# A change to a kernel

A Trainium2 kernel in raw Bass. Each change is traced through the code before it is run; then its result is given, and at the end why.

## The inputs

From the reference program:

~~~python
kernel_name = 'mk_vit_tower_cls_d1_tok_img768_r4_34ed23'
~~~

The reference program's inputs, by name, type and shape:

~~~text
x: float32 [16, 128, 128, 3]
cls_tok: float32 [1, 1, 192]
L0_tok_W: float32 [768, 192]
L0_tok_b: float32 [192]
L0_attn_Wq: float32 [12, 192, 16]
L0_attn_Wk: float32 [12, 192, 16]
L0_attn_Wv: float32 [12, 192, 16]
L0_attn_bq: float32 [12, 16]
L0_attn_bk: float32 [12, 16]
L0_attn_bv: float32 [12, 16]
L0_attn_Wo: float32 [192, 192]
L0_attn_bo: float32 [192]
L0_ffn_slot_params: float32 [192, 8, 4]
L0_ffn_scale: float32 []
L0_ffn_W_down: float32 [8, 192, 24]
L0_ffn_b_down: float32 [8, 24]
L0_ffn_W_up: float32 [8, 24, 192]
L0_ffn_b_up: float32 [8, 192]
~~~

## The kernel

This version passes the check below. Parts that the changes do not touch are left out, as marked.

~~~python
from contextlib import ExitStack
import concourse.bass as bass
from concourse import mybir
F32 = mybir.dt.float32
BF16 = mybir.dt.bfloat16
ALU = mybir.AluOpType
ACT = mybir.ActivationFunctionType
AX = mybir.AxisListType
B, NPATCH, D, PIX = 16, 64, 192, 768
HEADS, HD = 12, 16
TOK = NPATCH + 1
EXPERTS, SLOTS, HID = 8, 4, 24
NS = EXPERTS * SLOTS
PAIRS = B // 2
KC = 2
DC = D // KC
PC = PIX // 128
HC = HEADS // KC
HP = HEADS // 2
HPC = HP // KC
VW = 2 * HD + 2
QW = 32
NG = EXPERTS // 4
GROUPS = B // 4
EARLY_IMAGES = B - 4
ACT_HEADS = 3
SM_SCALE = HD ** -0.5
LN_EPS = 1e-5
L2_EPS = 1e-6
MASKED = -1e30
FIELDS_A = [("cls", D), ("btok", D), ("bo", D), ("bv", D), ("bq", KC), ("bk", KC), ("scale", 1)]
FIELDS_B = [("wq", KC * D), ("wk", KC * D), ("wv", KC * D)]
FIELDS_C = [("wo", KC * D), ("slots", KC * NS), ("wdown", KC * EXPERTS * QW), ("wup", NG * D), ("bdown", NG), ("bup", D)]
def width(fields):
    return sum(n for _, n in fields)
def offsets(fields):
    at, out = 0, {}
    for name, n in fields:
        out[name] = (at, n)
        at += n
    return out
def vit_tower_kernel(nc, xt, wtok, pack_a, pack_b, pack_c, out_tok, out_cls):
    with ExitStack() as ctx:
        def sb(name, shape, dt=F32):
            return ctx.enter_context(nc.sbuf_tensor(name, shape, dt))
        def sem(name):
            return ctx.enter_context(nc.semaphore(name))
        ident = sb("ident", [128, 128])
# ... lines 49 to 54 left out
        powers = sb("powers", [128, 3])
        halves = sb("halves", [DC, KC, SLOTS])
        wt = sb("wt", [128, PC, D])
        pa = sb("pa", [128, width(FIELDS_A)])
        pb = sb("pb", [DC, width(FIELDS_B)])
        pc = sb("pc", [128, width(FIELDS_C)])
        def field(name):
            for tile, fields in ((pa, FIELDS_A), (pb, FIELDS_B), (pc, FIELDS_C)):
                if name in offsets(fields):
                    a, n = offsets(fields)[name]
                    return tile[:, a:a + n]
        cls_in, b_tok, b_o, b_v = field("cls"), field("btok"), field("bo"), field("bv")
        b_q, b_k, slot_scale = field("bq"), field("bk"), field("scale")
        w_q = field("wq").rearrange("p (k n) -> p k n", k=KC)
        w_k = field("wk").rearrange("p (k n) -> p k n", k=KC)
# ... lines 70 to 104 left out
        xn_last = sb("xn_last", [128, D])
# ... lines 106 to 139 left out
        cc_sum = sb("cc_sum", [64, 1])
        cc_inv = sb("cc_inv", [64, 1])
        cc = sb("cc", [64, 4, NS])
        cls_comb_t = sb("cls_comb_t", [128, GROUPS, B])
        cls_out = sb("cls_out", [B, D])
        idle = sb("idle", [128, 2 * 128], BF16)
        table = sb("table", [128, 1])
        bank = [ctx.enter_context(nc.psum_tensor(f"bank{i}", [128, 512], F32)) for i in (4, 5, 6, 7)]
        s_ps = ctx.enter_context(nc.psum_tensor("s_ps", [128, KC, 512], F32))
        pt_ps = ctx.enter_context(nc.psum_tensor("pt_ps", [128, 2, 512], F32))
        qx_ps, kl_ps, vm_ps, o_ps = bank
        cls_ps = pt_ps[:, 0, :]
        cls_end_ps = s_ps[:, 1, :]
        tok_first_ps, tok_second_ps = vm_ps, s_ps[:, 0, :]
        hid_ps = s_ps[:, 0, :]
        ys_bank = [s_ps[:, 1, :], pt_ps[:, 0, :], pt_ps[:, 1, :], vm_ps]
        y_bank = [o_ps, pt_ps[:, 0, :], pt_ps[:, 1, :]]
        yc_ps = s_ps[:, 1, :]
        last_context_ps = pt_ps[:, 0, :]
        in_next, in_a, in_b, in_c = (sem(n) for n in ("in_next", "in_a", "in_b", "in_c"))
        in_first, in_wt = [sem("in_first_0"), sem("in_first_1")], [sem("in_wt_0"), sem("in_wt_1")]
        const_a, hidden_zero, slot_step, cls_step = (sem(n) for n in ("const_a", "hidden_zero", "slot_step", "cls_step"))
        idle_ready, cls_values, cls_bo, cls_xn_col, slot_inv_ready = (sem(n) for n in (
            "idle_ready", "cls_values", "cls_bo", "cls_xn_col", "slot_inv_ready"))
        (tok_done, ln1t_done, qk_done, v_done, s_done, pta_done, ptb_done, pv_done, ot_done, wo_done, xnt_done,
         ll_done, dc_done, xx_done) = (sem(n) for n in (
             "tok_done", "ln1t_done", "qk_done", "v_done", "s_done", "pta_done", "ptb_done", "pv_done", "ot_done",
             "wo_done", "xnt_done", "ll_done", "dc_done", "xx_done"))
        (h_ready, hbo_ready, ln1_step, ln1t_ready, q_ready, k_ready, km_act_ready, km_dve_ready, v_ready, smax_ready, ssub_ready,
         probs_ready, pta_ready, ptb_ready, pinv_ready, ctx_ready, ctxt_ready, h1_ready, ln2_step, xnt_ready,
         cmax_ready, cexp_ready, cinv_ready, comb_ready, dmax_ready, dexp_ready, dinv_ready, disp_ready,
         dcls_ready, dispt_ready, combt_ready, slots_ready) = (sem(n) for n in (
# ... lines 172 to 175 left out
             "comb_ready", "dmax_ready", "dexp_ready", "dinv_ready", "disp_ready", "dcls_ready", "dispt_ready",
             "combt_ready", "slots_ready"))
        passed = sem("passed")
        hid_done, hid_ready, ys_done, ys_ready, y_done, y_ready, yc_done, yc_ready, out_sp, out_act = (sem(n) for n in (
            "hid_done", "hid_ready", "ys_done", "ys_ready", "y_done", "y_ready", "yc_done", "yc_ready",
            "out_sp", "out_act"))
        SLOT_STEPS = 10
        WAIT_INPUTS, WAIT_EMBEDDING, WAIT_NORM1, WAIT_KEYS, WAIT_NORM2, WAIT_SOFTMAX, WAIT_GELU, WAIT_BIAS = (
            12, 0, 8, 0, 13, 0, 12, 6)
        IDENT, POWERS, HEAD_MASK, CAUSAL, CLS_HEADS, SLOT_MASK, CONSTANTS = 2, 5, 8, 12, 15, 18, 23
        LN1_STEPS, LN2_STEPS = 5, 7
        names = ("stats mean var_eps rstd ln ln_turned ln_t v_ps v v_heads v_turned v_t wo_ps h".split()
                 + [f"norm2_{i}" for i in range(1, LN2_STEPS)]
                 + "xn xn_turned xn_t logits max exp inv comb comb_turned comb_t".split())
        CLS = {name: i + 1 for i, name in enumerate(names)}
        def has(eng, s, n):
            if not isinstance(n, int) or n > 0:
                eng.wait_ge(s, n)
        def settled(eng):
            eng.sem_inc(passed, 1)
        def capped(n):
            return min(n, PAIRS) if isinstance(n, int) else n
        def all_slots(eng, run):
            def peeled(first, end):
                for t in range(first, end):
                    run(t, lambda k: 0 <= t + k < PAIRS)
            peeled(1, 2)
            with eng.Fori(2, PAIRS - 2) as t:
                run(t, lambda k: True)
            peeled(PAIRS - 2, PAIRS - 1)
        PC_PARTS = [slice(0, PC // 2), slice(PC // 2, PC)]
        block = ctx.enter_context(nc.Block())
        @block.sync
        def _(sp):
            for i, part in enumerate(PC_PARTS):
                sp.dma_start(wt[:, part, :], wtok[:, part, :]).then_inc(in_wt[i], 16)
            sp.dma_start(xt_next[:, :, :], xt[1]).then_inc(in_next, 16)
            sp.dma_start(pb[:, :], pack_b).then_inc(in_b, 16)
            sp.dma_start(pc[:, :], pack_c).then_inc(in_c, 16)
            with sp.Fori(2, PAIRS) as p:
                sp.wait_ge(tok_done, p)
                sp.dma_start(xt_next[:, :, :], xt[p]).then_inc(in_next, 16)
            for first, end in ((0, 3), (3, PAIRS - 2), (PAIRS - 1, PAIRS)):
                sp.wait_ge(y_ready, end)
                sp.dma_start(out_tok[:, first:end, :], h_all[:, first:end, :]).then_inc(out_sp, 16)
            sp.wait_ge(yc_ready, 1)
            sp.dma_start(out_cls, cls_out[:, :]).then_inc(out_sp, 16)
            sp.wait_ge(out_sp, 16 * 4)
        @block.gpsimd
        def _(pool):
            made = [0]
            def then(instruction):
                made[0] += 1
                instruction.then_inc(const_a, 1)
                pool.wait_ge(const_a, made[0])
            def keep(tile, compare, fill, base, pattern, channel):
                then(pool.affine_select(out=tile, in_=tile, compare_op=compare, fill=fill, base=base,
                                        pattern=pattern, channel_multiplier=channel))
# ... lines 234 to 257 left out
            def power(dst, src, exponents, step, n):
                pool.wait_ge(step, n)
                pool.tensor_tensor(dst, src, exponents, ALU.pow).then_inc(step, 1)
            def norm1_power(p):
                power(ln1_rstd[:, 1:2], ln1_rstd[:, 0:1], powers[:, 0:1], ln1_step, LN1_STEPS * p + 3)
            def residual(p):
                pool.wait_ge(h_ready, p + 1)
                pool.tensor_tensor(h_all[:, p, :], h_tok[:, :], b_o, ALU.add).then_inc(hbo_ready, 1)
            def norm2_powers(p):
                power(ln2_s[:, 2:4], ln2_s[:, 0:2], powers[:, 1:3], ln2_step, LN2_STEPS * p + 3)
            def cls_share(p):
                pool.wait_ge(disp_ready, p + 1)
                has(pool, xx_done, p)
                settled(pool)
                pool.tensor_scalar(disp_cls[:, :], ident[0:64, 0:64], disp[:, 128:129], None,
                                   ALU.mult).then_inc(dcls_ready, 1)
            def slot(t, there):
                norm2_powers(t - 1)
                if there(2):
                    norm1_power(t + 2)
                    residual(t + 2)
                cls_share(t - 1)
            pool.wait_ge(in_a, 16)
            norm1_power(0)
            power(c_rstd[:, 1:2], c_rstd[:, 0:1], powers[0:64, 0:1], cls_step, CLS["var_eps"])
            residual(0)
            norm1_power(1)
            residual(1)
            late_masks()
            power(slot_ss[:, :, :], slot_ss[:, :, :], halves[:, :, :], slot_step, 6)
            power(c2_s[:, 2:4], c2_s[:, 0:2], powers[0:64, 1:3], cls_step, CLS["norm2_3"])
            norm1_power(2)
# ... lines 290 to 296 left out
        def _(pe):
            mm, tr = pe.matmul, pe.transpose
            def two_transposes(dst, src, rows):
                for kc in range(KC):
                    last = tr(dst[0:DC, kc * rows:(kc + 1) * rows], src[0:rows, kc * DC:(kc + 1) * DC],
                              ident[0:rows, 0:rows])
                return last
            def two_chunks(dst, lhs, rhs, first=True):
                for kc in range(KC):
                    last = mm(dst, lhs(kc), rhs(kc), start=first and kc == 0, stop=kc == KC - 1)
                return last
            def keep_clock(n, bank):
                for _ in range(n):
                    mm(bank[:, 0:2 * 128], idle[:, 0:128], idle[:, :], start=True, stop=True)
            def cls_part(result):
                if result == "ln_turned":
                    pe.wait_ge(cls_step, CLS["ln"])
                    two_transposes(cls_ps, cls_ln, 64).then_inc(cls_step, 1)
                if result == "v_ps":
                    pe.wait_ge(cls_step, CLS["ln_t"])
                    two_chunks(cls_ps[0:64, 0:D], lambda k: cls_ln_t[:, k, :], lambda k: w_v[:, k, :])\
                        .then_inc(cls_step, 1)
                if result == "v_turned":
                    pe.wait_ge(cls_step, CLS["v_heads"])
                    two_transposes(cls_ps, cls_v, 64).then_inc(cls_step, 1)
                if result == "wo_ps":
                    pe.wait_ge(in_c, 16)
                    pe.wait_ge(cls_step, CLS["v_t"])
                    two_chunks(cls_ps[0:64, 0:D], lambda k: cls_v_t[:, k, :], lambda k: w_o[:, k, :])\
                        .then_inc(cls_step, 1)
                if result == "xn_turned":
                    pe.wait_ge(cls_step, CLS["xn"])
                    pe.wait_ge(q_ready, 2)
                    two_transposes(qx_ps, cls_xn, 64).then_inc(cls_step, 1)
                if result == "logits":
                    two_chunks(cls_end_ps[0:64, 0:NS], lambda k: cls_xn_t[:, k, :], lambda k: slot_dirs[:, k, 0, :])\
                        .then_inc(cls_step, 1)
                if result == "comb_turned":
                    pe.wait_ge(cls_step, CLS["comb"])
                    tr(cls_end_ps[:, 0:64], cc[:, :, :].rearrange("p b s -> p (b s)"), ident[0:64, 0:64])\
                        .then_inc(cls_step, 1)
            def queries_and_keys(p):
                pe.wait_ge(ln1t_ready, p + 1)
                has(pe, combt_ready, p - 2)
                has(pe, dispt_ready, p - 2)
                has(pe, ctxt_ready, p - 1)
                for m in range(KC):
                    q_rhs = lambda k: ln1_t[:, k, :, 1:TOK]
                    k_rhs = lambda k: ln1_t[:, k, :, :]
                    two_chunks(qx_ps[0:DC, m * 128:(m + 1) * 128], lambda k: w_q[:, k, m * DC:(m + 1) * DC], q_rhs)
                    last = two_chunks(kl_ps[0:DC, m * 2 * TOK:(m + 1) * 2 * TOK],
                                      lambda k: w_k[:, k, m * DC:(m + 1) * DC], k_rhs)
                last.then_inc(qk_done, 1)
            def embedding(p, bank, first=False):
                if not first:
                    pe.wait_ge(in_next, 16 * p)
                has(pe, slots_ready, p - 3)
                has(pe, v_ready, p - 1)
                x = xt_first if first else xt_next
                for c in range(PC):
                    for i, part in enumerate(PC_PARTS):
                        if first and c == part.start:
                            pe.wait_ge(in_wt[i], 16)
                            pe.wait_ge(in_first[i], 16)
                    last = mm(bank[:, 0:D], x[:, c, :], wt[:, c, :], start=c == 0, stop=c == PC - 1)
                last.then_inc(tok_done, 1)
            def values(p):
                has(pe, h_ready, capped(p + 2))
                two_chunks(vm_ps[0:64, 0:D], lambda k: ln1_t[:, k, 0, 1:TOK], lambda k: w_v[:, k, :])
                two_chunks(vm_ps[64:128, 0:D], lambda k: ln1_t[:, k, 1, 1:TOK], lambda k: w_v[:, k, :])\
                    .then_inc(v_done, 1)
            def scores(p, m, early):
                if m == 0:
                    if early and p == 0:
                        pe.wait_ge(const_a, CAUSAL)
                    pe.wait_ge(q_ready, p + 1)
                    pe.wait_ge(km_act_ready, p + 1)
                    pe.wait_ge(km_dve_ready, p + 1)
                has(pe, ssub_ready, KC * (p - 1) + m + 1)
                dst = s_ps[:, m, 0:HC * TOK]
                mm(dst, ident_b[:, :], causal[:, :, :].rearrange("p h j -> p (h j)"), start=True, stop=False,
                   skip_group_check=True)
                for b in range(2):
                    last = mm(s_ps[64 * b:64 * b + 64, m, 0:HC * TOK], q_t[:, m, 64 * b:64 * b + 64],
                              k_heads[:, m, b, :, :].rearrange("d h j -> d (h j)"), start=False, stop=True,
                              skip_group_check=True)
                last.then_inc(s_done, 1)
# ... lines 384 to 409 left out
            def turn_context(p, bank):
                pe.wait_ge(ctx_ready, p + 1)
                if bank is not last_context_ps:
                    has(pe, cexp_ready, p)
                    has(pe, dexp_ready, p)
                two_transposes(bank, ctx_n, 128).then_inc(ot_done, 1)
            def turn_norm1(p):
                pe.wait_ge(ln1_step, LN1_STEPS * (p + 1))
                has(pe, ctx_ready, p - 1)
                two_transposes(o_ps, ln1, 128).then_inc(ln1t_done, 1)
            def projection(p):
                pe.wait_ge(ctxt_ready, p + 1)
                has(pe, ln1t_ready, capped(p + 3))
                two_chunks(o_ps[:, 0:D], lambda k: ctx_t[:, k, :], lambda k: w_o[:, k, :]).then_inc(wo_done, 1)
            def turn_norm2(p, tokens):
                pe.wait_ge(ln2_step, LN2_STEPS * (p + 1))
                has(pe, q_ready, capped(p + 3))
                two_transposes(qx_ps, tokens, 128).then_inc(xnt_done, 1)
            def logits(p, early):
                pe.wait_ge(xnt_ready, p + 1)
                has(pe, k_ready, capped(p + 3))
                if early and p == 0:
                    pe.wait_ge(cls_xn_col, 1)
                    pe.wait_ge(const_a, SLOT_MASK)
                    pe.wait_ge(slot_step, SLOT_STEPS)
                two_chunks(kl_ps[:, 0:NS], lambda k: xn_t[:, k, 0:128], lambda k: slot_dirs[:, k, 0, :])
                mm(kl_ps[0:64, 64:64 + 129], ident_b[0:64, 0:64], slot_mask[:, :], start=True, stop=False)
                two_chunks(kl_ps[0:64, 64:64 + 129],
                           lambda k: slot_dirs[:, k, :, :].rearrange("p b s -> p (b s)"),
                           lambda k: xn_t[:, k, :], first=False).then_inc(ll_done, 1)
            def turn_weights(p):
                pe.wait_ge(disp_ready, p + 1)
                pe.wait_ge(comb_ready, p + 1)
                settled(pe)
                tr(qx_ps[:, 128:256], comb[:, :, :, :].rearrange("p c b s -> p (c b s)"), ident[:, :])
                tr(qx_ps[:, 0:64], disp[:, 0:128], ident[0:64, 0:64]).then_inc(dc_done, 1)
            def slot_inputs(p, tokens):
                pe.wait_ge(dispt_ready, p + 1)
                pe.wait_ge(dcls_ready, p + 1)
                has(pe, v_ready, capped(p + 3))
                for kc in range(KC):
                    mm(vm_ps[0:DC, kc * 64:(kc + 1) * 64], tokens[:, kc * DC:(kc + 1) * DC], disp_t[:, :],
                       start=True, stop=False)
                    last = mm(vm_ps[0:DC, kc * 64:(kc + 1) * 64], cls_xn[:, kc * DC:(kc + 1) * DC],
                              disp_cls[:, :], start=False, stop=True)
                last.then_inc(xx_done, 1)
# ... lines 456 to 480 left out
            def hidden_units(images):
                for n in range(EXPERTS):
                    g, j = divmod(n, 4)
                    at = g * 64 + images.start * SLOTS
                    last = two_chunks(hid_ps[32 * j:32 * j + 32, at:at + len(images) * SLOTS],
                                      lambda k: w_down[:, k, n, :],
                                      lambda k: slots_t[:, k, images.start:images.stop, n * SLOTS:(n + 1) * SLOTS])
                last.then_inc(hid_done, 1)
            def slot_outputs(c):
                for g in range(NG):
                    if c == GROUPS - 1:
                        pe.wait_ge(hid_ready, EXPERTS + 4 * (g + 1))
                    last = mm(ys_bank[c][:, 0:D],
                              hidden[:, g, 4 * c:4 * c + 4, :, :].rearrange("p b e s -> p (b e s)"),
                              w_up[:, g, :], start=g == 0, stop=g == NG - 1)
                last.then_inc(ys_done, 1)
            def token_outputs(p):
                pe.wait_ge(combt_ready, p + 1)
                if p == 0:
                    pe.wait_ge(h1_ready, PAIRS)
                pe.wait_ge(ys_ready, max(p // 2 + 1, min(p + 1, len(y_bank))))
                has(pe, y_ready, p + 1 - len(y_bank))
                half = slice(64 * (p % 2), 64 * (p % 2) + 64)
                mm(y_bank[p % 3][:, 0:D], comb_t[half, p, :], y_slots[half, p // 2, :], start=True, stop=True)\
                    .then_inc(y_done, 1)
            def cls_outputs(c):
                pe.wait_ge(ys_ready, c + 1)
                last = mm(yc_ps[0:B, 0:D], cls_comb_t[:, c, :], y_slots[:, c, :], start=c == 0, stop=c == GROUPS - 1)
                if c == GROUPS - 1:
                    last.then_inc(yc_done, 1)
            pe.wait_ge(idle_ready, 1)
            keep_clock(WAIT_INPUTS, vm_ps)
            embedding(0, tok_first_ps, True)
            embedding(1, tok_second_ps)
            pe.wait_ge(const_a, IDENT)
            turn_norm1(0)
            cls_part("ln_turned")
            keep_clock(WAIT_NORM1, qx_ps)
            pe.wait_ge(cls_step, CLS["ln_t"])
            pe.wait_ge(in_b, 16)
            queries_and_keys(0)
            cls_part("v_ps")
            values(0)
            turn_norm1(1)
            cls_part("v_turned")
            pe.wait_ge(q_ready, 1)
            pe.wait_ge(k_ready, 1)
            queries_and_keys(1)
            scores(0, 0, True)
            scores(0, 1, True)
            cls_part("wo_ps")
            embedding(2, vm_ps)
            pe.wait_ge(cls_bo, 1)
            turn_probs(0)
            context(0, True)
# ... lines 536 to 549 left out
            keep_clock(WAIT_SOFTMAX, vm_ps)
            context(PAIRS - 1, True)
            turn_norm2(PAIRS - 2, xn)
            turn_context(PAIRS - 1, last_context_ps)
            logits(PAIRS - 2, True)
            projection(PAIRS - 1)
            turn_weights(PAIRS - 2)
            cls_part("comb_turned")
            pe.wait_ge(cls_step, CLS["comb_t"])
            pe.wait_ge(hid_ready, EXPERTS)
            slot_outputs(0)
            slot_outputs(1)
            slot_inputs(PAIRS - 2, xn)
            pe.wait_ge(combt_ready, PAIRS - 1)
            turn_norm2(PAIRS - 1, xn_last)
            slot_outputs(2)
            logits(PAIRS - 1, True)
            for p in range(3):
                token_outputs(p)
            cls_outputs(0)
            turn_weights(PAIRS - 1)
            for p in range(3, EARLY_IMAGES // 2):
                token_outputs(p)
# ... lines 573 to 584 left out
        def _(dve):
# ... lines 586 to 593 left out
            def cls_statistics():
                dve.bn_stats(c_bn[:, :], cls_in[0:64]).then_inc(cls_step, 1)
                dve.wait_ge(cls_step, CLS["stats"])
                dve.bn_aggr(c_mv[:, :], c_bn[:, :]).then_inc(cls_step, 1)
                dve.wait_ge(cls_step, CLS["mean"])
                dve.tensor_scalar(c_rstd[:, 0:1], c_mv[:, 1:2], LN_EPS, None, ALU.add).then_inc(cls_step, 1)
            def cls_norm():
                dve.wait_ge(cls_step, CLS["rstd"])
                dve.tensor_scalar(cls_ln[:, :], cls_in[0:64], c_mv[:, 0:1], c_rstd[:, 1:2], ALU.subtract, ALU.mult)\
                   .then_inc(cls_step, 1)
            def cls_value():
                dve.wait_ge(cls_step, CLS["v_ps"])
                dve.tensor_tensor(cls_v[:, :], cls_ps[0:64, 0:D], b_v[0:64], ALU.add).then_inc(cls_step, 1)
                dve.wait_ge(cls_step, CLS["v"])
                dve.tensor_copy(cls_v_heads[:, :, 0:2 * HD], cls_v[0:HEADS].rearrange("h (p w) -> h p w", p=HP))\
                   .then_inc(cls_step, 1)
                dve.wait_ge(cls_step, CLS["v_heads"])
                dve.wait_ge(const_a, CLS_HEADS)
                dve.tensor_tensor(cls_v_heads[:, :, 0:2 * HD], cls_v_heads[:, :, 0:2 * HD],
                                  cls_head_mask[:, :, 0:2 * HD], ALU.mult)
                dve.tensor_copy(cls_v_heads[:, :, 2 * HD:VW], cls_head_mask[:, :, 2 * HD:VW])\
                   .then_inc(cls_values, 1)
# ... lines 616 to 624 left out
            def norm2_scaled(mv, s, src, dst, step, base):
                dve.wait_ge(step, base + 4)
                dve.tensor_scalar(s[:, 4:5], s[:, 2:3], L2_EPS, s[:, 3:4], ALU.mult, ALU.add).then_inc(step, 1)
                dve.wait_ge(step, base + 5)
                dve.reciprocal(s[:, 5:6], s[:, 4:5]).then_inc(step, 1)
                dve.wait_ge(step, base + 6)
                dve.tensor_scalar(dst, src, mv[:, 0:1], s[:, 5:6], ALU.subtract, ALU.mult).then_inc(step, 1)
            def cls_output():
                dve.wait_ge(cls_step, CLS["wo_ps"])
                dve.tensor_tensor(cls_h[:, :], cls_ps[0:64, 0:D], b_o[0:64], ALU.add).then_inc(cls_bo, 1)
                dve.wait_ge(cls_bo, 1)
                dve.tensor_tensor(cls_h[:, :], cls_h[:, :], cls_in[0:64], ALU.add).then_inc(cls_step, 1)
                dve.wait_ge(cls_step, CLS["h"])
                norm2_variance(c2_bn, c2_mv, c2_s, cls_h[:, :], cls_step, CLS["h"])
            def cls_norm2():
                norm2_scaled(c2_mv, c2_s, cls_h[:, :], cls_xn[:, :], cls_step, CLS["h"])
            def cls_largest_logit():
                dve.wait_ge(cls_step, CLS["logits"])
                dve.tensor_reduce(cc_max[:, :], cls_end_ps[0:64, 0:NS], AX.X, ALU.max, negate=True)\
                   .then_inc(cls_step, 1)
            def cls_weights():
                dve.wait_ge(cls_step, CLS["exp"])
                dve.reciprocal(cc_inv[:, :], cc_sum[:, :]).then_inc(cls_step, 1)
                dve.wait_ge(cls_step, CLS["inv"])
                for b in range(4):
                    last = dve.tensor_scalar(cc[:, b, :], cc_exp[:, :], cc_inv[:, 0:1], None, ALU.mult)
                last.then_inc(cls_step, 1)
            def cls_rows():
                dve.wait_ge(cls_step, CLS["comb_turned"])
                dve.wait_ge(const_a, CONSTANTS)
                dve.tensor_scalar(cls_comb_t[:, :, :], cls_row_mask[:, :, :], cls_end_ps[:, 0:1], None, ALU.mult)\
                   .then_inc(cls_step, 1)
            def slot_directions():
                dve.wait_ge(in_c, 16)
                dve.tensor_tensor(slot_sq[:, :, :], slots_in, slots_in, ALU.mult).then_inc(slot_step, 1)
                dve.wait_ge(slot_step, 5)
                dve.tensor_reduce(slot_ss[:, :, :], slot_sq[:, :, :].rearrange("d k (n s) -> d k s n", s=SLOTS),
                                  AX.X, ALU.add).then_inc(slot_step, 1)
                dve.wait_ge(slot_step, 7)
                dve.tensor_scalar(slot_ss[:, :, :], slot_ss[:, :, :], L2_EPS, None, ALU.add).then_inc(slot_step, 1)
                dve.wait_ge(slot_step, 8)
                dve.reciprocal(slot_inv[:, :, :], slot_ss[:, :, :]).then_inc(slot_step, 1)
                dve.wait_ge(slot_step, 9)
                dve.tensor_scalar(slot_inv[:, :, :], slot_inv[:, :, :], slot_scale[0:DC], None, ALU.mult)\
                   .then_inc(slot_inv_ready, 1)
                dve.wait_ge(slot_inv_ready, 1)
                for k in range(KC):
                    for b in range(2):
                        last = dve.tensor_tensor(
                            slot_dirs[:, k, b, :].rearrange("d (n s) -> d n s", s=SLOTS),
                            slots_in[:, k, :].rearrange("d (n s) -> d n s", s=SLOTS),
                            slot_inv[:, k, :].unsqueeze(1).to_broadcast([DC, EXPERTS, SLOTS]), ALU.mult)
                last.then_inc(slot_step, 1)
            def largest_scores(p):
                src = s_ps[:, :, 0:HC * TOK].rearrange("p m (h j) -> p m h j", j=TOK)
                for m in range(KC):
                    dve.wait_ge(s_done, KC * p + m + 1)
                    dve.tensor_reduce(s_max[:, m * HC:(m + 1) * HC], src[:, m], AX.X, ALU.max).then_inc(smax_ready, 1)
                for m in range(KC):
                    dve.wait_ge(smax_ready, KC * p + m + 1)
                    has(dve, probs_ready, KC * (p - 1) + m + 1)
                    dve.tensor_tensor(
                        s_sub[:, m * HC:(m + 1) * HC, :], src[:, m],
                        s_max[:, m * HC:(m + 1) * HC].unsqueeze(2).to_broadcast([128, HC, TOK]), ALU.subtract)\
                       .then_inc(ssub_ready, 1)
            def residual_and_variance(p):
                dve.wait_ge(wo_done, p + 1)
                dve.wait_ge(hbo_ready, p + 1)
                dve.tensor_tensor(h_all[:, p, :], o_ps[:, 0:D], h_all[:, p, :], ALU.add).then_inc(h1_ready, 1)
                dve.wait_ge(h1_ready, p + 1)
                norm2_variance(ln2_bn, ln2_mv, ln2_s, h_all[:, p, :], ln2_step, LN2_STEPS * p)
            def norm2(p, tokens):
                if tokens is xn:
                    has(dve, xx_done, p)
                norm2_scaled(ln2_mv, ln2_s, h_all[:, p, :], tokens[:, :], ln2_step, LN2_STEPS * p)
            def spread_keys(p, early):
                dve.wait_ge(k_ready, p + 1)
                has(dve, s_done, KC * p)
                if early and p == 0:
                    dve.wait_ge(const_a, HEAD_MASK)
                for h in range(ACT_HEADS, HC):
                    last = dve.tensor_scalar(k_heads[:, :, :, h, :],
                                             k_t[:, :, :].rearrange("d m (b j) -> d m b j", j=TOK),
                                             head_mask[:, h:h + 1], None, ALU.mult)
                last.then_inc(km_dve_ready, 1)
            def norm1_statistics(p, bank):
                dve.wait_ge(tok_done, p + 1)
                has(dve, hbo_ready, p)
                has(dve, ln1_step, LN1_STEPS * p)
                dve.tensor_tensor(h_tok[:, :], bank[:, 0:D], b_tok, ALU.add).then_inc(h_ready, 1)
                dve.wait_ge(h_ready, p + 1)
                dve.bn_stats(ln1_bn[:, :], h_tok[:, :]).then_inc(ln1_step, 1)
                dve.wait_ge(ln1_step, LN1_STEPS * p + 1)
                settled(dve)
                dve.bn_aggr(ln1_mv[:, :], ln1_bn[:, :]).then_inc(ln1_step, 1)
                dve.wait_ge(ln1_step, LN1_STEPS * p + 2)
                dve.tensor_scalar(ln1_rstd[:, 0:1], ln1_mv[:, 1:2], LN_EPS, None, ALU.add).then_inc(ln1_step, 1)
            def norm1(p):
                dve.wait_ge(ln1_step, LN1_STEPS * p + 4)
                has(dve, ln1t_done, p)
                dve.tensor_scalar(ln1[:, :], h_tok[:, :], ln1_mv[:, 0:1], ln1_rstd[:, 1:2],
                                  ALU.subtract, ALU.mult).then_inc(ln1_step, 1)
            def largest_logits(p):
                dve.wait_ge(ll_done, p + 1)
                has(dve, cexp_ready, p)
                has(dve, dexp_ready, p)
                dve.tensor_reduce(c_max[:, :], kl_ps[:, 0:NS], AX.X, ALU.max, negate=True).then_inc(cmax_ready, 1)
                dve.tensor_reduce(d_max[:, :], kl_ps[0:64, 64:64 + 129], AX.X, ALU.max, negate=True)\
                   .then_inc(dmax_ready, 1)
# ... lines 734 to 745 left out
            def routing_weights(p):
                dve.wait_ge(cexp_ready, p + 1)
                dve.reciprocal(c_inv[:, :], c_sum[:, :]).then_inc(cinv_ready, 1)
                dve.wait_ge(dexp_ready, p + 1)
                dve.reciprocal(d_inv[:, :], d_sum[:, :]).then_inc(dinv_ready, 1)
                dve.wait_ge(cinv_ready, p + 1)
                has(dve, dc_done, p)
                has(dve, dcls_ready, p)
                for b in range(2):
                    rows = slice(64 * b, 64 * b + 64)
                    last = dve.tensor_scalar(comb[rows, :, b, :], c_exp[rows].unsqueeze(1).to_broadcast([64, 2, NS]),
                                             c_inv[rows, 0:1], None, ALU.mult)
                last.then_inc(comb_ready, 1)
                dve.wait_ge(dinv_ready, p + 1)
                dve.tensor_scalar(disp[:, :], d_exp[:, :], d_inv[:, 0:1], None, ALU.mult).then_inc(disp_ready, 1)
            def spread_values(p):
                dve.wait_ge(v_done, p + 1)
                has(dve, pv_done, p)
                for b in range(2):
                    rows = slice(64 * b, 64 * b + 64)
                    for e in range(2):
                        head = lambda x: x[rows].rearrange("p (i e d) -> p e i d", e=2, d=HD)[:, e]
                        last = dve.tensor_tensor(v_pairs[64 * e:64 * e + 64, b, :, HD * e:HD * e + HD],
                                                 head(vm_ps[:, 0:D]), head(b_v), ALU.add)
                last.then_inc(v_ready, 1)
# ... lines 771 to 784 left out
            def slot_biases(c):
                dve.wait_ge(ys_done, c + 1)
                dve.tensor_tensor(y_slots[:, c, :], ys_bank[c][:, 0:D], b_up, ALU.add).then_inc(ys_ready, 1)
            def token_residual(p):
                dve.wait_ge(y_done, p + 1)
                dve.tensor_tensor(h_all[:, p, :], y_bank[p % 3][:, 0:D], h_all[:, p, :], ALU.add).then_inc(y_ready, 1)
            dve.wait_ge(in_a, 16)
            norm1_statistics(0, tok_first_ps)
            cls_statistics()
            norm1(0)
            cls_norm()
            norm1_statistics(1, tok_second_ps)
            cls_value()
            norm1(1)
            spread_keys(0, True)
            spread_values(0)
            slot_directions()
            largest_scores(0)
            cls_output()
            spread_keys(1, True)
            norm1_statistics(2, vm_ps)
            cls_norm2()
            norm1(2)
            normalise_context(0)
            spread_values(1)
            all_slots(dve, slot)
# ... lines 811 to 813 left out
            cls_largest_logit()
            normalise_context(PAIRS - 1)
            largest_logits(PAIRS - 2)
            cls_weights()
            residual_and_variance(PAIRS - 1)
            routing_weights(PAIRS - 2)
            norm2(PAIRS - 1, xn_last)
            cls_rows()
            slot_biases(0)
            slot_biases(1)
            largest_logits(PAIRS - 1)
            slot_biases(2)
            routing_weights(PAIRS - 1)
            for p in range(EARLY_IMAGES // 2):
# ... lines 828 to 832 left out
            dve.tensor_tensor(cls_out[:, :], yc_ps[0:B, 0:D], cls_h[0:B, :], ALU.add).then_inc(yc_ready, 1)
        @block.scalar
        def _(act):
            for i, part in enumerate(PC_PARTS):
                act.dma_start(xt_first[:, part, :], xt[0, :, part, :]).then_inc(in_first[i], 16)
            act.dma_start(pa[:, :], pack_a).then_inc(in_a, 16)
            def load_table(function):
                act.wait_ge(idle_ready, 1)
                act.activation(table[:, :], table[:, :], function)
            def halves_of(ps, n):
                return ps[0:DC, 0:2 * n].rearrange("p (k r) -> p k r", k=KC)
            def exponentials(p):
                has(act, ptb_done, p)
                for m in range(KC):
                    heads = slice(m * HC, (m + 1) * HC)
                    act.wait_ge(ssub_ready, KC * p + m + 1)
                    last = act.activation(probs[:, heads, :], s_sub[:, heads, 1:TOK], ACT.Exp, scale=SM_SCALE)
                    if m == KC - 1:
                        last = act.activation(probs_cls[:, :], s_sub[:, :, 0], ACT.Exp, scale=SM_SCALE)
                    last.then_inc(probs_ready, 1)
            def queries(p):
                act.wait_ge(qk_done, p + 1)
                has(act, s_done, KC * p)
                for m in range(KC):
                    last = act.activation(q_t[:, m, :], qx_ps[0:DC, m * 128:(m + 1) * 128], ACT.Identity,
                                          bias=b_q[0:DC, m:m + 1])
                last.then_inc(q_ready, 1)
            def keys(p):
                has(act, km_dve_ready, p)
                for m in range(KC):
                    last = act.activation(k_t[:, m, :], kl_ps[0:DC, m * 2 * TOK:(m + 1) * 2 * TOK], ACT.Identity,
                                          bias=b_k[0:DC, m:m + 1])
                last.then_inc(k_ready, 1)
            def spread_keys(p, early):
                if early and p == 0:
                    act.wait_ge(const_a, HEAD_MASK)
                act.wait_ge(k_ready, p + 1)
                for h in range(ACT_HEADS):
                    last = act.activation(k_heads[:, :, :, h, :],
                                          k_t[:, :, :].rearrange("d m (b j) -> d m b j", j=TOK), ACT.Copy,
                                          scale=head_mask[:, h:h + 1])
                last.then_inc(km_act_ready, 1)
            def turned_norm2(p):
                act.wait_ge(xnt_done, p + 1)
                has(act, ll_done, p)
                act.activation(xn_t[:, :, 0:128], halves_of(qx_ps, 128), ACT.Copy).then_inc(xnt_ready, 1)
            def turned_probs(p):
                act.wait_ge(pta_done, p + 1)
# ... lines 881 to 886 left out
            def routing(p):
                act.wait_ge(cmax_ready, p + 1)
                act.wait_ge(dmax_ready, p + 1)
                has(act, comb_ready, p)
                act.activation(c_exp[:, :], kl_ps[:, 0:NS], ACT.Exp, bias=c_max[:, 0:1],
                               accum_out=c_sum[:, 0:1]).then_inc(cexp_ready, 1)
                has(act, disp_ready, p)
                act.activation(d_exp[:, :], kl_ps[0:64, 64:64 + 129], ACT.Exp, bias=d_max[:, 0:1],
                               accum_out=d_sum[:, 0:1]).then_inc(dexp_ready, 1)
            def turned_weights(p):
                act.wait_ge(dc_done, p + 1)
                has(act, xx_done, p)
                act.activation(disp_t[:, :], qx_ps[:, 0:64], ACT.Copy).then_inc(dispt_ready, 1)
                act.activation(comb_t[:, p, :], qx_ps[:, 128:256], ACT.Copy).then_inc(combt_ready, 1)
            def turned_context(p, bank):
                act.wait_ge(ot_done, p + 1)
                has(act, wo_done, p)
                act.activation(ctx_t[:, :, :], halves_of(bank, 128), ACT.Copy).then_inc(ctxt_ready, 1)
# ... lines 905 to 912 left out
            def slot_inputs(p):
                act.wait_ge(xx_done, p + 1)
                act.activation(slots_t[:, :, bass.ds(2 * p, 2), :].rearrange("d k b s -> d k (b s)"),
                               halves_of(vm_ps, 64), ACT.Copy).then_inc(slots_ready, 1)
            def slot(t, there):
                exponentials(t)
# ... lines 919 to 929 left out
            def hidden_units(images):
                for n in range(EXPERTS):
                    g, j = divmod(n, 4)
                    rows = slice(32 * j, 32 * j + 32)
                    at = g * 64 + images.start * SLOTS
                    act.activation(hidden[rows, g, images.start:images.stop, n, :],
                                   hid_ps[rows, at:at + len(images) * SLOTS].rearrange("p (b s) -> p b s", s=SLOTS),
                                   ACT.Gelu, bias=b_down[rows, g:g + 1]).then_inc(hid_ready, 1)
            turned_norm1(0)
            act.wait_ge(cls_step, CLS["ln_turned"])
# ... lines 940 to 944 left out
            spread_keys(0, True)
            act.wait_ge(cls_step, CLS["v_turned"])
            act.activation(cls_v_t[:, :, :], halves_of(cls_ps, 64), ACT.Copy).then_inc(cls_step, 1)
            queries(1)
# ... lines 949 to 952 left out
            act.wait_ge(cls_step, CLS["xn_turned"])
            act.activation(cls_xn_t[:, :, :], halves_of(qx_ps, 64), ACT.Copy).then_inc(cls_step, 1)
            act.activation(xn_t[:, :, 128:129], halves_of(qx_ps, 64)[:, :, 0:1], ACT.Copy).then_inc(cls_xn_col, 1)
            turned_context(0, kl_ps)
            turned_norm1(2)
# ... lines 958 to 964 left out
            turned_context(PAIRS - 1, last_context_ps)
            routing(PAIRS - 2)
            act.wait_ge(hid_done, 1)
            act.wait_ge(hidden_zero, 1)
            hidden_units(range(0, EARLY_IMAGES))
            turned_weights(PAIRS - 2)
            load_table(ACT.Exp)
            slot_inputs(PAIRS - 2)
            turned_norm2(PAIRS - 1)
            routing(PAIRS - 1)
            load_table(ACT.Gelu)
            turned_weights(PAIRS - 1)
            slot_inputs(PAIRS - 1)
            act.wait_ge(hid_done, 2)
            hidden_units(range(EARLY_IMAGES, B))
            act.wait_ge(y_ready, PAIRS - 1)
            act.dma_start(out_tok[:, PAIRS - 2, :], h_all[:, PAIRS - 2, :]).then_inc(out_act, 16)
            act.wait_ge(out_act, 16)
def _packed(np, fields, arrays, rows):
    got = np.zeros((rows, width(fields)), np.float32)
    at = 0
    for name, n in fields:
        a = arrays[name]
        got[:a.shape[0], at:at + n] = a.reshape(a.shape[0], n)
        at += n
    return got
def kernel(**inputs):
# ... lines 992 to 998 left out
    wt = a["tok_W"].reshape(PC, 128, D).transpose(1, 0, 2)
    def rows(v, n=128):
        return np.broadcast_to(v.reshape(1, -1), (n, v.size))
    def chunks(w):
        return w.reshape(KC, DC, -1).transpose(1, 0, 2)
    def heads(w):
        return chunks(w.transpose(1, 0, 2).reshape(D, D))
    wdown = np.zeros((DC, KC, EXPERTS, QW), np.float32)
    wdown[:, :, :, :HID] = chunks(a["ffn_W_down"].transpose(1, 0, 2)).reshape(DC, KC, EXPERTS, HID)
    wup = np.zeros((4, QW, NG, D), np.float32)
    wup[:, :HID] = a["ffn_W_up"].reshape(NG, 4, HID, D).transpose(1, 2, 0, 3)
    bdown = np.zeros((4, QW, NG), np.float32)
    bdown[:, :HID] = a["ffn_b_down"].reshape(NG, 4, HID).transpose(1, 2, 0)
    bup = np.broadcast_to(a["ffn_b_up"][None, :, None, :], (4, EXPERTS, SLOTS, D)).reshape(128, D)
    pack_a = _packed(np, FIELDS_A, {
        "cls": rows(a["cls_tok"]), "btok": rows(a["tok_b"]), "bo": rows(a["attn_bo"]), "bv": rows(a["attn_bv"]),
        "bq": a["attn_bq"].reshape(KC, DC).T, "bk": a["attn_bk"].reshape(KC, DC).T,
        "scale": rows(a["ffn_scale"])}, 128)
    pack_b = _packed(np, FIELDS_B, {
        "wq": heads(a["attn_Wq"]), "wk": heads(a["attn_Wk"]), "wv": heads(a["attn_Wv"])}, DC)
    pack_c = _packed(np, FIELDS_C, {
        "wo": chunks(a["attn_Wo"]), "slots": chunks(a["ffn_slot_params"].reshape(D, NS)), "wdown": wdown,
        "wup": wup.reshape(128, NG * D), "bdown": bdown.reshape(128, NG), "bup": bup}, 128)
    nc = bacc.Bacc("TRN2", target_bir_lowering=False, num_devices=1)
    arrays, args = {}, []
    for name, v in (("xt", x), ("wtok", wt), ("pack_a", pack_a), ("pack_b", pack_b), ("pack_c", pack_c)):
        arrays[name] = np.ascontiguousarray(v)
        args.append(nc.dram_tensor(name, arrays[name].shape, F32, kind="ExternalInput").ap())
    args.append(nc.dram_tensor("out_tok", (128, PAIRS, D), F32, kind="ExternalOutput").ap())
    args.append(nc.dram_tensor("out_cls", (B, D), F32, kind="ExternalOutput").ap())
    vit_tower_kernel(nc, *args)
    r = run_bass_kernel_spmd(nc, [arrays], core_ids=[0])
    out = np.empty((B, TOK, D), np.float32)
# ... lines 1032 to 1035 left out
~~~

## The check

Each version is built for the chip and then run in the instruction-level simulator with its race detector on. The run must end, and the outputs must be finite and agree with the reference within bounds. A version can fail by a data race, a semaphore race, a deadlock, NaN or inf, wrong values, a read of memory that it has not written, or a refusal by the build. The simulator fills memory that was never written with NaN and refuses most reads of bytes that still belong to an earlier tile. The race detector takes semaphore waits and drains, with what follows from them, as order. Queue order serves between TensorE's matmuls and transposes, except in the row-tile case below; on another engine it does not order a compute instruction's write after an earlier compute instruction's read, whatever the distance. It also counts as data races, when nothing orders them, two engines on one PSUM bank and 32-partition quadrant, reads included; two matmuls from different row tiles of one tiling mode into one bank and quadrant; and two Pool instructions in which different Q7 cores both read or both write the same 16 partitions, the cores being counted from each operand's start partition. A wait on an engine's compute instruction covers its earlier compute instructions. Most reads of SBUF or PSUM bytes last written under another tensor's name are refused, padding included.

## Change 1, to the kernel above

~~~diff
--- before.py
+++ after.py
@@ -28,8 +28,9 @@
 LN_EPS = 1e-5
 L2_EPS = 1e-6
 MASKED = -1e30
-FIELDS_A = [("cls", D), ("btok", D), ("bo", D), ("bv", D), ("bq", KC), ("bk", KC), ("scale", 1)]
+FIELDS_A = [("cls", D), ("btok", D), ("bq", KC), ("bk", KC), ("scale", 1)]
 FIELDS_B = [("wq", KC * D), ("wk", KC * D), ("wv", KC * D)]
+FIELDS_D = [("bo", D), ("bv", D)]
 FIELDS_C = [("wo", KC * D), ("slots", KC * NS), ("wdown", KC * EXPERTS * QW), ("wup", NG * D), ("bdown", NG), ("bup", D)]
 def width(fields):
     return sum(n for _, n in fields)
@@ -39,7 +40,7 @@
         out[name] = (at, n)
         at += n
     return out
-def vit_tower_kernel(nc, xt, wtok, pack_a, pack_b, pack_c, out_tok, out_cls):
+def vit_tower_kernel(nc, xt, wtok, pack_a, pack_b, pack_d, pack_c, out_tok, out_cls):
     with ExitStack() as ctx:
         def sb(name, shape, dt=F32):
             return ctx.enter_context(nc.sbuf_tensor(name, shape, dt))
@@ -58,8 +59,9 @@
         pa = sb("pa", [128, width(FIELDS_A)])
         pb = sb("pb", [DC, width(FIELDS_B)])
         pc = sb("pc", [128, width(FIELDS_C)])
+        pd = sb("pd", [128, width(FIELDS_D)])
         def field(name):
-            for tile, fields in ((pa, FIELDS_A), (pb, FIELDS_B), (pc, FIELDS_C)):
+            for tile, fields in ((pa, FIELDS_A), (pb, FIELDS_B), (pc, FIELDS_C), (pd, FIELDS_D)):
                 if name in offsets(fields):
                     a, n = offsets(fields)[name]
                     return tile[:, a:a + n]
@@ -156,7 +158,7 @@
         y_bank = [o_ps, pt_ps[:, 0, :], pt_ps[:, 1, :]]
         yc_ps = s_ps[:, 1, :]
         last_context_ps = pt_ps[:, 0, :]
-        in_next, in_a, in_b, in_c = (sem(n) for n in ("in_next", "in_a", "in_b", "in_c"))
+        in_next, in_a, in_b, in_c, in_d = (sem(n) for n in ("in_next", "in_a", "in_b", "in_c", "in_d"))
         in_first, in_wt = [sem("in_first_0"), sem("in_first_1")], [sem("in_wt_0"), sem("in_wt_1")]
         const_a, hidden_zero, slot_step, cls_step = (sem(n) for n in ("const_a", "hidden_zero", "slot_step", "cls_step"))
         idle_ready, cls_values, cls_bo, cls_xn_col, slot_inv_ready = (sem(n) for n in (
@@ -180,8 +182,8 @@
             "hid_done", "hid_ready", "ys_done", "ys_ready", "y_done", "y_ready", "yc_done", "yc_ready",
             "out_sp", "out_act"))
         SLOT_STEPS = 10
-        WAIT_INPUTS, WAIT_EMBEDDING, WAIT_NORM1, WAIT_KEYS, WAIT_NORM2, WAIT_SOFTMAX, WAIT_GELU, WAIT_BIAS = (
-            12, 0, 8, 0, 13, 0, 12, 6)
+        WAIT_INPUTS, WAIT_NORM1, WAIT_COPY, WAIT_NORM2, WAIT_SOFTMAX, WAIT_ROUTING, WAIT_GELU, WAIT_BIAS = (
+            15, 8, 6, 13, 8, 20, 12, 6)
         IDENT, POWERS, HEAD_MASK, CAUSAL, CLS_HEADS, SLOT_MASK, CONSTANTS = 2, 5, 8, 12, 15, 18, 23
         LN1_STEPS, LN2_STEPS = 5, 7
         names = ("stats mean var_eps rstd ln ln_turned ln_t v_ps v v_heads v_turned v_t wo_ps h".split()
@@ -277,9 +279,9 @@
                     norm1_power(t + 2)
                     residual(t + 2)
                 cls_share(t - 1)
-            pool.wait_ge(in_a, 16)
             norm1_power(0)
             power(c_rstd[:, 1:2], c_rstd[:, 0:1], powers[0:64, 0:1], cls_step, CLS["var_eps"])
+            pool.wait_ge(in_d, 16)
             residual(0)
             norm1_power(1)
             residual(1)
@@ -512,20 +514,21 @@
             keep_clock(WAIT_INPUTS, vm_ps)
             embedding(0, tok_first_ps, True)
             embedding(1, tok_second_ps)
+            keep_clock(WAIT_NORM1, qx_ps)
             pe.wait_ge(const_a, IDENT)
             turn_norm1(0)
             cls_part("ln_turned")
-            keep_clock(WAIT_NORM1, qx_ps)
+            keep_clock(WAIT_COPY, qx_ps)
             pe.wait_ge(cls_step, CLS["ln_t"])
             pe.wait_ge(in_b, 16)
             queries_and_keys(0)
+            turn_norm1(1)
+            values(0)
             cls_part("v_ps")
-            values(0)
-            turn_norm1(1)
-            cls_part("v_turned")
             pe.wait_ge(q_ready, 1)
             pe.wait_ge(k_ready, 1)
             queries_and_keys(1)
+            cls_part("v_turned")
             scores(0, 0, True)
             scores(0, 1, True)
             cls_part("wo_ps")
@@ -553,17 +556,18 @@
             turn_context(PAIRS - 1, last_context_ps)
             logits(PAIRS - 2, True)
             projection(PAIRS - 1)
+            cls_part("comb_turned")
+            keep_clock(WAIT_ROUTING, vm_ps)
             turn_weights(PAIRS - 2)
-            cls_part("comb_turned")
             pe.wait_ge(cls_step, CLS["comb_t"])
             pe.wait_ge(hid_ready, EXPERTS)
             slot_outputs(0)
+            pe.wait_ge(combt_ready, PAIRS - 1)
+            turn_norm2(PAIRS - 1, xn_last)
             slot_outputs(1)
             slot_inputs(PAIRS - 2, xn)
-            pe.wait_ge(combt_ready, PAIRS - 1)
-            turn_norm2(PAIRS - 1, xn_last)
+            logits(PAIRS - 1, True)
             slot_outputs(2)
-            logits(PAIRS - 1, True)
             for p in range(3):
                 token_outputs(p)
             cls_outputs(0)
@@ -602,6 +606,7 @@
                 dve.tensor_scalar(cls_ln[:, :], cls_in[0:64], c_mv[:, 0:1], c_rstd[:, 1:2], ALU.subtract, ALU.mult)\
                    .then_inc(cls_step, 1)
             def cls_value():
+                dve.wait_ge(in_d, 16)
                 dve.wait_ge(cls_step, CLS["v_ps"])
                 dve.tensor_tensor(cls_v[:, :], cls_ps[0:64, 0:D], b_v[0:64], ALU.add).then_inc(cls_step, 1)
                 dve.wait_ge(cls_step, CLS["v"])
@@ -654,12 +659,13 @@
                 dve.wait_ge(const_a, CONSTANTS)
                 dve.tensor_scalar(cls_comb_t[:, :, :], cls_row_mask[:, :, :], cls_end_ps[:, 0:1], None, ALU.mult)\
                    .then_inc(cls_step, 1)
-            def slot_directions():
+            def slot_squares():
                 dve.wait_ge(in_c, 16)
                 dve.tensor_tensor(slot_sq[:, :, :], slots_in, slots_in, ALU.mult).then_inc(slot_step, 1)
                 dve.wait_ge(slot_step, 5)
                 dve.tensor_reduce(slot_ss[:, :, :], slot_sq[:, :, :].rearrange("d k (n s) -> d k s n", s=SLOTS),
                                   AX.X, ALU.add).then_inc(slot_step, 1)
+            def slot_directions():
                 dve.wait_ge(slot_step, 7)
                 dve.tensor_scalar(slot_ss[:, :, :], slot_ss[:, :, :], L2_EPS, None, ALU.add).then_inc(slot_step, 1)
                 dve.wait_ge(slot_step, 8)
@@ -794,13 +800,14 @@
             norm1(0)
             cls_norm()
             norm1_statistics(1, tok_second_ps)
+            norm1(1)
             cls_value()
-            norm1(1)
             spread_keys(0, True)
             spread_values(0)
-            slot_directions()
+            slot_squares()
             largest_scores(0)
             cls_output()
+            slot_directions()
             spread_keys(1, True)
             norm1_statistics(2, vm_ps)
             cls_norm2()
@@ -817,8 +824,8 @@
             cls_weights()
             residual_and_variance(PAIRS - 1)
             routing_weights(PAIRS - 2)
+            cls_rows()
             norm2(PAIRS - 1, xn_last)
-            cls_rows()
             slot_biases(0)
             slot_biases(1)
             largest_logits(PAIRS - 1)
@@ -836,6 +843,7 @@
             for i, part in enumerate(PC_PARTS):
                 act.dma_start(xt_first[:, part, :], xt[0, :, part, :]).then_inc(in_first[i], 16)
             act.dma_start(pa[:, :], pack_a).then_inc(in_a, 16)
+            act.dma_start(pd[:, :], pack_d).then_inc(in_d, 16)
             def load_table(function):
                 act.wait_ge(idle_ready, 1)
                 act.activation(table[:, :], table[:, :], function)
@@ -968,9 +976,9 @@
             act.wait_ge(hidden_zero, 1)
             hidden_units(range(0, EARLY_IMAGES))
             turned_weights(PAIRS - 2)
+            turned_norm2(PAIRS - 1)
             load_table(ACT.Exp)
             slot_inputs(PAIRS - 2)
-            turned_norm2(PAIRS - 1)
             routing(PAIRS - 1)
             load_table(ACT.Gelu)
             turned_weights(PAIRS - 1)
@@ -1011,9 +1019,10 @@
     bdown[:, :HID] = a["ffn_b_down"].reshape(NG, 4, HID).transpose(1, 2, 0)
     bup = np.broadcast_to(a["ffn_b_up"][None, :, None, :], (4, EXPERTS, SLOTS, D)).reshape(128, D)
     pack_a = _packed(np, FIELDS_A, {
-        "cls": rows(a["cls_tok"]), "btok": rows(a["tok_b"]), "bo": rows(a["attn_bo"]), "bv": rows(a["attn_bv"]),
+        "cls": rows(a["cls_tok"]), "btok": rows(a["tok_b"]),
         "bq": a["attn_bq"].reshape(KC, DC).T, "bk": a["attn_bk"].reshape(KC, DC).T,
         "scale": rows(a["ffn_scale"])}, 128)
+    pack_d = _packed(np, FIELDS_D, {"bo": rows(a["attn_bo"]), "bv": rows(a["attn_bv"])}, 128)
     pack_b = _packed(np, FIELDS_B, {
         "wq": heads(a["attn_Wq"]), "wk": heads(a["attn_Wk"]), "wv": heads(a["attn_Wv"])}, DC)
     pack_c = _packed(np, FIELDS_C, {
@@ -1021,7 +1030,7 @@
         "wup": wup.reshape(128, NG * D), "bdown": bdown.reshape(128, NG), "bup": bup}, 128)
     nc = bacc.Bacc("TRN2", target_bir_lowering=False, num_devices=1)
     arrays, args = {}, []
-    for name, v in (("xt", x), ("wtok", wt), ("pack_a", pack_a), ("pack_b", pack_b), ("pack_c", pack_c)):
+    for name, v in (("xt", x), ("wtok", wt), ("pack_a", pack_a), ("pack_b", pack_b), ("pack_d", pack_d), ("pack_c", pack_c)):
         arrays[name] = np.ascontiguousarray(v)
         args.append(nc.dram_tensor(name, arrays[name].shape, F32, kind="ExternalInput").ap())
     args.append(nc.dram_tensor("out_tok", (128, PAIRS, D), F32, kind="ExternalOutput").ap())
~~~

### Trace

1. The hunks, in order.
- FIELDS_A loses `bo`, `bv`; new FIELDS_D holds them. The signature gains `pack_d`; new tile `pd` [128, 384]; `field` searches it; new semaphore `in_d`.
- The keep-clock counts change: inputs 15, copy 6, softmax 8 (was 0), routing 20.
- Pool: `wait_ge(in_a, 16)` goes; `wait_ge(in_d, 16)` comes before `residual(0)`.
- PE start: keep-clocks on qx_ps; `turn_norm1(1)` before `values(0)`; `v_ps` after both; `v_turned` after `queries_and_keys(1)`.
- PE end: `comb_turned` and keep-clock on vm_ps before `turn_weights(6)`; `turn_norm2(7)` before `slot_outputs(1)`; `logits(7)` before `slot_outputs(2)`.
- DVE: `in_d` wait in `cls_value`; `slot_directions` split; `norm1(1)` before `cls_value`; `slot_directions` after `cls_output`; `cls_rows` before `norm2(7)`.
- ACT: DMA of `pd`; `turned_norm2(7)` before the table load and `slot_inputs(6)`.
- Host: `pack_d` is built and passed between b and c.

2. Do the arguments match? The host list is xt, wtok, a, b, d, c, then the outputs; the signature is `xt, wtok, pack_a, pack_b, pack_d, pack_c`. They match. `pack_d` has 128 rows of 384, like `pd`. What `pa` loses `pd` takes, so SBUF does not grow.

3. Who reads `b_o` and `b_v`? Pool's `residual` reads b_o after `pool.wait_ge(in_d, 16)`. DVE's `cls_value` waits in_d before reading b_v; `spread_values` and `cls_output` follow it on that engine. The full 16 of the single DMA on in_d means landed data, as the Trainium skill's DMA page states.

4. Does Pool still need in_a? `norm1_power(0)` waits ln1_step >= 3, reads ln1_rstd and `powers`, and touches no `pa` field. The c_rstd power waits cls_step 3. DVE keeps `dve.wait_ge(in_a, 16)`. The removed wait protected only b_o in the printed lines; late_masks is left out.

5. CLS values: rstd 4, ln 5, ln_turned 6, ln_t 7, v_ps 8, v 9, v_heads 10, v_turned 11, v_t 12, wo_ps 13, h 14, xn 21, exp 26, comb 28, comb_turned 29, comb_t 30. Does the new start deadlock? PE `turn_norm1(1)` waits ln1_step 10. DVE `norm1(1)` waits ln1_step 9 (Pool's `norm1_power(1)`, after in_d and `residual(0)`) and ln1t_done 1, from `turn_norm1(0)`. `norm1_statistics(1)` waits hbo_ready 1, from `residual(0)`, which needs h_ready 1 and in_d. None of these needs `cls_value`.

6. `values(0)` waits h_ready 2, made before DVE's `norm1(1)`. Then `v_ps` waits 7 and brings cls_step to 8; DVE makes 9 and 10. `queries_and_keys(1)` needs ln1t_ready 2. ACT's `queries(1)` stands after `act.wait_ge(cls_step, CLS["v_turned"])`; it needs qk_done 2, which needs `turned_norm1(1)`. In the passing order `turned_norm1(1)` therefore had to sit before `queries(1)`, that is in lines 940-944, before the v_turned wait. So PE reaches `v_turned` after `queries_and_keys(1)` and ACT is released. No cycle.

7. Is ln1_t overwritten under `values(0)`? `values(0)` reads `ln1_t[:, k, 0, 1:TOK]`. `turn_norm1(1)` now increments ln1t_done to 2 before it, and `turned_norm1(1)` on ACT writes ln1_t. Formerly the wait for ln1t_done 2 covered `values(0)` by PE order. Now a wait on v_done 1 is needed within `turned_norm1`, which is left out (lines 905-912). The printed lines neither show nor exclude it. If present, it is met, since `values(0)` needs nothing from that copy. This stays the open point. The reads in `queries_and_keys(0)` remain covered, for those matmuls precede `turn_norm1(1)`.

8. o_ps: `turn_norm1(1)` overwrites the bank that `turned_norm1(0)` read; `queries_and_keys(0)` waits ln1t_ready 1 first. cls_ps: `v_ps` waits ln_t 7, after ACT's copy, and `v_turned` waits 10, after DVE's read. `scores(0, 0)` writes s_ps bank 0, once tok_second_ps, read before h_ready 2, which `values(0)` awaited. `embedding(2, vm_ps)` waits v_ready 1.

9. The two keep-clocks after the embeddings at the start write qx_ps columns 0:256. The first call precedes any use, the second precedes `queries_and_keys(0)`; no engine reads qx_ps until qk_done 1, and the region is rewritten with start by then. Operand `idle` is covered by `pe.wait_ge(idle_ready, 1)`.

10. slot_step after the split: squares and reduce take it to 6, Pool's power waits 6 and gives 7, DVE continues with 8, 9, 10. Between them DVE runs `largest_scores(0)` and `cls_output`. The latter waits wo_ps 13, which PE gives after scores, with v_t 12 from ACT and in_c. `logits(0)` wants slot_step 10, which comes after `cls_output`; PE's needed cls_bo wait is met inside `cls_output`. The body of norm2_variance is left out; Pool's power on `CLS["norm2_3"]` follows the slot power, already enabled by 6.

11. Does `keep_clock(8, vm_ps)` before `context(7)` race? The last vm_ps reader is ACT's `slot_inputs(5)`, giving slots_ready 6. The early PE `hidden_units` reads slots_t for images 0 to 11; its call is not among the printed lines after this keep-clock and before `pe.wait_ge(hid_ready, EXPERTS)`, so it sits in 536-549, and it must have slots_ready 6 for its operand. That covers the ACT read. v_ready 8 is awaited by `slot_inputs(5)` through `capped(p + 3)`, so the DVE read is also covered.

12. `keep_clock(20, vm_ps)` after `comb_turned`: vm_ps has only the previous keep-clock in it, and `slot_inputs(6)` rewrites it later on PE with start=True. No reader lies between.

13. `comb_turned` earlier: it waits comb 28 from `cls_weights`, which stands on DVE before `routing_weights(6)`; it does not need `turn_weights(6)`. DVE's `cls_rows` waits 29 and has `residual_and_variance(7)` (wo_done 8, from `projection(7)`, already issued) and `routing_weights(6)` in front. `slot_outputs(0)` overwrites s_ps bank 1 only after comb_t 30.

14. `turn_norm2(7)` writes qx_ps after `pe.wait_ge(combt_ready, PAIRS - 1)`, that is after both ACT reads of `turned_weights(6)`. It waits ln2_step 56 from `norm2(7)`, which stands before `slot_biases(0)` and, beside its own steps, waits only Pool's power. ACT's `turned_norm2(7)` comes after `turned_weights(6)`, waits xnt_done 8 and ll_done 7; xn_t is free then. ACT `slot_inputs(6)` follows with xx_done 7; PE `slot_inputs(6)` needs dispt_ready 7 and dcls_ready 7. No cycle.

15. `logits(7)` waits xnt_ready 8, given by ACT after `routing(6)`, so kl_ps is free; DVE's maximum read precedes disp_ready 7, awaited in `turn_weights(6)`. DVE runs slot_biases(0), (1), `largest_logits(7)`, slot_biases(2), the same order as PE's. `slot_outputs(1)` takes pt_ps bank 0, last read by `turned_context(7)`; `projection(7)` waited ctxt_ready 8.

16. Weighed: every printed chain closes. The riskiest new access is the ln1_t rewrite against `values(0)` in step 7, whose closing line is in the unseen `turned_norm1`; a missing v_done wait would be a data race. The printed lines, with `pe.wait_ge(ln1_step, ...)` and `has(pe, h_ready, capped(p + 2))` closing the other new orders, show no fault, so a pass is forecast.

Verdict before the run: it passes the check (chance of passing: 73 in 100).

### Result

The version failed with a data race.

~~~text
RaceCondition: Single-core race (core 0)
READ(table) without proper synchronization with prior op WRITE(table) which is Activation instruction #189, but this READ is only synchronized with Activation instructions through #188.
Prior Instruction I-1721 : ACT Activation wait:S[idle_ready]>=1 out=[dt.float32@table_set:[[1, 128], [1, 1]]] in=[dt.float32@table_set:[[1, 128], [1, 1]], 0, 1, 0] func=ActivationFunctionType.Exp 
Current Instruction I-1731 : ACT Activation wait:S[idle_ready]>=1 out=[dt.float32@table_set:[[1, 128], [1, 1]]] in=[dt.float32@table_set:[[1, 128], [1, 1]], 0, 1, 0] func=ActivationFunctionType.Gelu 
~~~

## Trying a fix

I-1731, the `Gelu` load, reads `table` after the `Exp` load I-1721, Activation instruction #189, wrote it; its order reaches only #188, the copy in `turned_norm2(PAIRS - 1)`. Both loads wait only `idle_ready`. The passing order had `Exp` load, slot copy, norm copy: xnt_ready 8, PE `logits(7)`, ll_done 8, DVE cmax_ready 8 and ACT `routing(7)` ordered the `Exp` load before `Gelu`. The change moved the norm copy ahead of the `Exp` load, so that chain starts at #188. ACT queue order does not replace it. The repair needs a wait on an ACT instruction after #189. `slot_inputs(6)` raises slots_ready to 7, so waiting for PAIRS - 1 before the `Gelu` load supplies it and keeps the new order. No later printed load remains.

~~~diff
--- before.py
+++ after.py
@@ -981,4 +981,5 @@
             slot_inputs(PAIRS - 2)
             routing(PAIRS - 1)
+            act.wait_ge(slots_ready, PAIRS - 1)
             load_table(ACT.Gelu)
             turned_weights(PAIRS - 1)
~~~

The seventh slots_ready increment comes from `slot_inputs(6)`, issued after the `Exp` load, so the wait covers #189 and cannot block on a later instruction. PE `slot_inputs(7)` still waits dispt_ready 8, which covers ACT's vm_ps read. No memory or increment count changes. The remaining risk is a left-out tail line that relied on xnt_ready 8 following the slot copy; a pass is likely. Chance of passing: 87 in 100.

The patched version passed the check.

The pass confirms that waiting for slots_ready 7 puts the `Exp` load before the `Gelu` load; the patched version was not run on a chip. The patch cures the fault and keeps the reordering. The `Gelu` load can no longer overlap the slot copy's completion. "The repair needs a wait on an ACT instruction after #189" is too narrow: a semaphore on #189 itself would serve. No other printed place needs mending.

## Why change 1 failed

The rule comes from the message and the check: ACT queue order alone does not order a read after an earlier ACT write, while a wait on an engine's compute instruction covers its earlier compute instructions. The old position of the norm copy, behind the `Exp` load, gave that cover. Outside `load_table` no printed line uses the value in `table`.

The trace in hindsight. Step 14 is true as far as it goes, but it leaves out the deciding access. It says "ACT's `turned_norm2(7)` comes after `turned_weights(6)`, waits xnt_done 8 and ll_done 7; xn_t is free then", and stops at the moved call's own operands. It assumed that moving the call took no order away from its neighbours. Step 1 had noted that the call crossed the table load, but no step asked who reads and writes `table`.

The body of `load_table`, with the same tile as input and output and a wait on `idle_ready` alone, showed the need. Step 15 already followed `xnt_ready` for kl_ps; the same walk, on to `routing(7)`, would have shown what no longer lay inside the chain.

Step 16's "every printed chain closes" is false for that reason, and so is its claim that the printed lines "show no fault": both loads and the body of `load_table` are printed. The open point from step 7, `ln1_t` against `values(0)`, is no fault that the check finds: the patched version keeps that order and passed.

To carry over. When an instruction that increments a semaphore moves ahead of a neighbour on its own engine, recheck every later access, on that engine or another, that relied on that increment to cover the neighbour, dummy scratch operands such as `table` included.
